# A change to a kernel

A Trainium2 kernel in raw Bass. Each change is traced through the code before it is run; then its result is given, and at the end why.

## The inputs

From the reference program:

~~~python
kernel_name = 'mk_vit_tower_postln_d1_tok_img768_r4_0e045a'
~~~

The reference program's inputs, by name, type and shape:

~~~text
x: float32 [64, 3, 224, 224]
L0_tok_W: float32 [192, 768]
L0_attn_log_slope: float32 [12]
L0_attn_Wq: float32 [192, 192]
L0_attn_Wk: float32 [192, 192]
L0_attn_Wv: float32 [192, 192]
L0_attn_Wo: float32 [192, 192]
L0_attn_Wg1: float32 [192, 16]
L0_attn_Wg2: float32 [16, 192]
L0_attn_ln_w: float32 [192]
L0_attn_ln_b: float32 [192]
L0_ffn_slots: float32 [64, 192]
L0_ffn_scale: float32 [64]
L0_ffn_fc1_weight: float32 [64, 192, 768]
L0_ffn_fc1_bias: float32 [64, 768]
L0_ffn_fc2_weight: float32 [64, 768, 192]
L0_ffn_fc2_bias: float32 [64, 192]
L0_ffn_norm_weight: float32 [192]
~~~

## The kernel

This version passes the check below. Parts that the changes do not touch are left out, as marked.

~~~python
from contextlib import ExitStack
import concourse.bass as bass
from concourse import mybir
F32 = mybir.dt.float32
F32R = mybir.dt.float32r
ALU = mybir.AluOpType
ACT = mybir.ActivationFunctionType
AX = mybir.AxisListType.X
NB, C_IN, IMG, PATCH = 64, 3, 224, 16
GRID = IMG // PATCH
TOK = GRID * GRID
T = TOK // 2
PT = 2 * TOK
NP = NB // 2
D = 192
KP = PATCH * PATCH * C_IN // 128
G = D // 2
H = 12
HD = D // H
HG = H // 2
S = 64
F = 768
# ... lines 23 to 30 stand in the diff
BANK = 512
EPS = 1e-5
ORDER = [(0, 0), (0, 1), (1, 0), (1, 1)]
UH = HG // 2
# ... lines 35 to 47 stand in the diff
            return ctx.enter_context(nc.sbuf_tensor(name, shape, F32))
        def sem(name):
            return ctx.enter_context(nc.semaphore(name))
        ps = ctx.enter_context(nc.psum_tensor("ps", [128, 8, BANK], F32))
        yT = sb("yT", [G + 1, 2, S, NB])
        ident = sb("ident", [128, 128])
        b2 = sb("b2", [128, D])
        region_at = nc.sbuf_base
        assert region_at % 32 == 0, region_at
        fence = sb("fence", [128, REGION])
        def placer(at):
            at = [at]
            def place(name, shape, dtype=F32):
                size = 4
                for n in shape[1:]:
                    size *= n
                t = nc.alloc_sbuf_tensor_at(name, shape, dtype, offset=at[0])
                at[0] += -(-size // 32) * 32
                assert at[0] <= region_at + 4 * fence.shape[1], (name, at[0] - region_at)
                return t
            return place
        place = placer(region_at)
        x_sb = place("x_sb", [128, KP, PT])
        xh, xl = place("xh", [128, KP, PT], F32R), place("xl", [128, KP, PT], F32R)
        wh, wl = place("wh", [128, KP, D], F32R), place("wl", [128, KP, D], F32R)
        pjh, pjl = place("pjh", [G, 3, 2, D], F32R), place("pjl", [G, 3, 2, D], F32R)
        hT = place("hT", [G, 2, PT])
        hTh, hTl = place("hTh", [G, 2, PT], F32R), place("hTl", [G, 2, PT], F32R)
        kT = place("kT", [G, 2, PT])
        kh, kl = place("kh", [G, 2, PT], F32R), place("kl", [G, 2, PT], F32R)
        qT, ql = place("qT", [G, 2, PT]), place("ql", [G, 2, PT])
        qh = place("qh", [G, 2, PT], F32R)
        qmh, qml = place("qmh", [G, 2, HG, PT], F32R), place("qml", [G, 2, HG, PT], F32R)
        qd = place("qd", [G, 2, 2, T])
        vpad = place("vpad", [T, 4, H * 32])
        dec = place("dec", [T, H, T])
        gt = place("gt", [G, 2, PT])
        kts = place("kts", [T, 2, D])
        state = place("state", [G, 4, G])
        wv = place("wv", [G, 2, D])
        p_sb = place("p_sb", [T, 2, UNITS, UH * T])
        place = placer(region_at + QM_AT)
        wst = place("wst", [128, KP, D])
        pst = place("pst", [G, 3, 2, D])
        wg1, wg2 = place("wg1", [16, D]), place("wg2", [16, D])
# ... lines 93 to 108 stand in the diff
        tok = t2
        h2 = sb("h2", [T, 4, D])
        xn = sb("xn", [T, 4, D])
        tokT = sb("tokT", [G, 2, PT])
        wo = sb("wo", [G, 2, D])
        slT = sb("slT", [G, 2, S])
        mask = sb("mask", [G, HG])
        slope, rslope = sb("slope", [T, H]), sb("rslope", [G, 2])
        left = sb("left", [T, 1])
        kdec = sb("kdec", [T, H])
        qdec = sb("qdec", [G, 2, T])
        lnw, lnb, nw = sb("lnw", [T, D]), sb("lnb", [T, D]), sb("nw", [T, D])
        slst = sb("slst", [S, 4])
        st1, mv1 = sb("st1", [T, 4, 6]), sb("mv1", [T, 4, 2])
        st2, mv2 = sb("st2", [T, 4, 6]), sb("mv2", [T, 4, 2])
        rstd1, rstd2, rr, ms = (sb(n, [T, 4]) for n in ("rstd1", "rstd2", "rr", "ms"))
        ss, nrm, invn = (sb(n, [T, 4]) for n in ("ss", "nrm", "invn"))
        expo = sb("expo", [128, 4, 4])
        ve = sb("ve", [128, 5, 4])
        Ls, Es, Dn = sb("Ls", [128, TOK]), sb("Es", [128, TOK]), sb("Dn", [128, TOK])
        lmx, lneg, lsum, lrec = (sb(n, [128, 1]) for n in ("lmx", "lneg", "lsum", "lrec"))
        DT = sb("DT", [T, 2, 128])
        Lc, Ec, Cn = (sb(n, [T, 4, S]) for n in ("Lc", "Ec", "Cn"))
        cmx, csum, crec = (sb(n, [T, 4]) for n in ("cmx", "csum", "crec"))
        ysb = sb("ysb", [128, D])
        warm = sb("warm", [1, 2])
        cst = sb("cst", [128, TOK])
        st3, mv3 = sb("st3", [T, 2, 4, 6]), sb("mv3", [T, 2, 4, 2])
        rstd3, nb3 = sb("rstd3", [T, 2, 4]), sb("nb3", [T, 2, 4])
        loaded, ident_st, mask_st, dist_st = sem("loaded"), sem("ident_st"), sem("mask_st"), sem("dist_st")
        expo_st = sem("expo_st")
        zeroed, dec_exp, dec_rdy = sem("zeroed"), sem("dec_exp"), sem("dec_rdy")
        wg_mm, wg_sb, wo_halved = sem("wg_mm"), sem("wg_sb"), sem("wo_halved")
        sl_st, slT_mm, slT_sb = sem("sl_st"), sem("slT_mm"), sem("slT_sb")
        x_loaded = sem("x_loaded")
        hT_mm, hT_sb = sem("hT_mm"), sem("hT_sb")
        xh_rdy, xl_rdy = sem("xh_rdy"), sem("xl_rdy")
# ... lines 146 to 148 left out
        qh_rdy, ql_rdy, qd_rdy = sem("qh_rdy"), sem("ql_rdy"), sem("qd_rdy")
        kt_mm, kts_rdy, s_mm, s_sb = sem("kt_mm"), sem("kts_rdy"), sem("s_mm"), sem("s_sb")
        w_split, tables = sem("w_split"), sem("tables")
        g_mm, g_sb = sem("g_mm"), sem("g_sb")
# ... lines 153 to 156 left out
        sc_mm, p_rdy = sem("sc_mm"), sem("p_rdy")
        pv_mm, og_sb = sem("pv_mm"), sem("og_sb")
# ... lines 159 to 163 left out
        ve1_rdy, ve2_rdy, ve3_rdy, ve4_rdy = (sem(n) for n in ("ve1_rdy", "ve2_rdy", "ve3_rdy", "ve4_rdy"))
# ... lines 165 to 175 left out
        w_loaded = [sem(f"w_loaded{n}") for n in range(RING)]
        ybuf_rdy, fc1_mm, gelu_rdy = sem("ybuf_rdy"), sem("fc1_mm"), sem("gelu_rdy")
        tr_mm, hgT_rdy, fc2_mm, y2st_rdy = (sem(n) for n in ("tr_mm", "hgT_rdy", "fc2_mm", "y2st_rdy"))
        y2_stored = [sem("y2_stored0"), sem("y2_stored1")]
        h2r_loaded = [sem(f"h2r_loaded{n}") for n in range(DEEP)]
        y2r_loaded = [sem(f"y2r_loaded{n}") for n in range(DEEP)]
        cbuf_loaded = [sem(f"cbuf_loaded{n}") for n in range(DEEP)]
# ... lines 183 to 189 stand in the diff
            step(2, True, True, True, False, True)
            with eng.Fori(3, NP - 1) as i:
                step(i, True, True, True, True, True)
            step(NP - 1, True, True, True, True, False)
            step(NP, False, True, True, True, False)
            step(NP + 1, False, False, True, True, False)
        def phase2(eng, step):
            for n in range(RING):
                step(n, n, 0)
# ... lines 199 to 204 stand in the diff
            with eng.Fori(1, NP // DEEP) as w:
                for n in range(DEEP):
                    step(DEEP * w + n, n, w)
        def at_start(w):
            return isinstance(w, int) and w == 0
        block = ctx.enter_context(nc.Block())
        @block.sync
        def _(sp):
            loads = [
                (wst[:, :, :], W), (pst[:, 0:2], Wqk), (wv[:, :, :], Wv), (wo[:, :, :], Wo), (wg1[:, :], Wg1T),
                (wg2[:, :], Wg2), (slope[:, :], log_slope.partition_broadcast(T)), (rslope[:, :], row_slope),
                (lnw[:, :], ln_w.partition_broadcast(T)), (lnb[:, :], ln_b.partition_broadcast(T)),
                (nw[:, :], norm_w.partition_broadcast(T)), (sl[:, :], slots), (slst[:, 3:4], scale),
                (b2[0:S, :], fc2b), (b2[S:128, :], fc2b),
            ]
            assert len(loads) == N_LOADS
            sp.dma_start(x_sb[:, :, :], xT[0]).then_inc(x_loaded, 16)
# ... lines 222 to 229 stand in the diff
                sp.dma_start(h2_dram[j], h2[:, :, :]).then_inc(h2_stored, 16)
            def store_comb(j):
                sp.wait_ge(cb_sb, j + 1)
                sp.dma_start(comb_dram[j], cst[:, :]).then_inc(comb_stored, 16)
            def load_x(i):
                sp.wait_ge(xl_rdy, KP * i)
                sp.dma_start(x_sb[:, :, :], xT[i]).then_inc(x_loaded, 16)
            load_x(1)
            def step(i, c, d):
                if c:
                    store_h2(i - 1)
                load_x(i + 2)
                if d:
                    store_comb(i - 2)
            step(0, False, False)
            step(1, True, False)
            with sp.Fori(2, NP - 2) as i:
# ... lines 247 to 268 stand in the diff
                if more:
                    load_weights(u + RING, n)
            with sp.Fori(0, TURNS - 1) as v:
# ... lines 272 to 298 stand in the diff
                      allow_small_or_imprecise_dtypes=True).then_inc(dist_st, 1)
            pool.wait_ge(dist_st, 1)
            pool.iota(steps[:, :], [[1, T]], base=0, channel_multiplier=0,
                      allow_small_or_imprecise_dtypes=True).then_inc(dist_st, 1)
            pool.wait_ge(dist_st, 2)
# ... lines 304 to 318 left out
            pool.tensor_tensor(slst[:, 1:2], slst[:, 0:1], expo[0:S, 1, 0:1], ALU.pow).then_inc(sl_st, 1)
# ... lines 320 to 323 left out
                               pattern=[[0, H], [1, T]], channel_multiplier=-1).then_inc(dec_rdy, 1)
            def split_x(i, chunks):
                for k in chunks:
                    pool.wait_ge(xh_rdy, 2 * i + k // (KP // 2) + 1)
                    pool.tensor_tensor(xl[:, k], x_sb[:, k], xh[:, k].bitcast(F32), ALU.subtract)\
# ... lines 329 to 334 stand in the diff
                    pool.wait_ge(qh_rdy, i + 1)
                    pool.tensor_tensor(ql[:, :, :], qT[:, :, :], qh[:, :, :].bitcast(F32), ALU.subtract)\
                        .then_inc(ql_rdy, 1)
                    pool.wait_ge(kh_rdy, i + 1)
                    pool.tensor_tensor(kl[:, :, :], kT[:, :, :], kh[:, :, :].bitcast(F32), ALU.subtract)\
                        .then_inc(kl_rdy, 1)
                if c:
                    second_norm(i - 1)
                if a:
                    for g in range(2):
                        pool.wait_ge(q_sb, 2 * i + g + 1)
                        pool.tensor_tensor(qd[:, g], qT[:, g].rearrange("p (a c m) -> p a c m", a=2, c=2)[:, :, 1],
                                           qdec[:, g].unsqueeze(1).to_broadcast([G, 2, T]), ALU.mult)\
# ... lines 348 to 358 stand in the diff
            def first_norm(j):
                pool.wait_ge(mv1_rdy, 4 * j + 4)
                pool.tensor_tensor(ve[0:T, 0], mv1[:, :, 1], expo[0:T, 3], ALU.add).then_inc(ve1_rdy, 1)
                pool.wait_ge(ve1_rdy, j + 1)
                pool.tensor_tensor(rstd1[:, :], ve[0:T, 0], expo[0:T, 0], ALU.pow).then_inc(rstd1_rdy, 1)
            def second_norm(j):
                pool.wait_ge(mv2_rdy, 4 * j + 4)
                pool.tensor_tensor(ve[0:T, 1], mv2[:, :, 1], expo[0:T, 3], ALU.add).then_inc(ve2_rdy, 1)
                pool.wait_ge(ve2_rdy, j + 1)
                pool.tensor_tensor(rstd2[:, :], ve[0:T, 1], expo[0:T, 0], ALU.pow).then_inc(rstd2_rdy, 1)
# ... lines 369 to 373 left out
                pool.tensor_tensor(ve[0:T, 2], ms[:, :], expo[0:T, 3], ALU.add).then_inc(ve3_rdy, 1)
                pool.wait_ge(ve3_rdy, j + 1)
                pool.tensor_tensor(rr[:, :], ve[0:T, 2], expo[0:T, 0], ALU.pow).then_inc(rr_rdy, 1)
            def tokens(j):
                pool.wait_ge(nrm_rdy, j + 1)
                pool.tensor_tensor(invn[:, :], nrm[:, :], expo[0:T, 0], ALU.pow).then_inc(invn_rdy, 1)
# ... lines 380 to 383 left out
            def dispatch_weights(j):
                pool.wait_ge(lmx_rdy, j + 1)
                pool.tensor_tensor(lneg[:, :], lmx[:, :], expo[:, 2, 0:1], ALU.mult).then_inc(lneg_rdy, 1)
                pool.wait_ge(lrec_rdy, j + 1)
                pool.tensor_tensor(Dn[:, :], Es[:, :], lrec[:, 0:1].to_broadcast([128, TOK]), ALU.mult).then_inc(Dn_rdy, 1)
            def combine_weights(j):
                pool.wait_ge(crec_rdy, j + 1)
                pool.tensor_tensor(Cn[:, :, :], Ec[:, :, :], crec[:, :].unsqueeze(2).to_broadcast([T, 4, S]),
                                   ALU.mult).then_inc(Cn_rdy, 1)
            phase1(pool, step)
            pool.wait_ge(yT_sb, 2 * NP)
            pool.wait_ge(zeroed, 3)
            def slot_step(u, n, v):
                if not (isinstance(u, int) and u < 2):
                    pool.wait_ge(fc1_mm, u - 1)
# ... lines 399 to 409 stand in the diff
                pool.wait_ge(ve4_rdy, p + 1)
                pool.tensor_tensor(rstd3[:, par], ve[0:T, 3 + par], expo[0:T, 0], ALU.pow).then_inc(rstd3_rdy, 1)
            def out_step(p, n, w):
                bias(p, n, w)
                if not (at_start(w) and n == 0):
                    out_rstd(p - 1, 1 - n % 2)
            phase3(pool, out_step)
            out_rstd(NP - 1, 1)
        @block.scalar
        def _(act):
            act.wait_ge(loaded, 16 * N_LOADS)
            act.wait_ge(dist_st, 4)
            for h in range(H):
                act.activation(dec[:, h, :], dist[:, :], ACT.Exp, scale=slope[:, h:h + 1]).then_inc(dec_exp, 1)
            act.activation(kdec[:, :], slope[:, :], ACT.Exp, scale=left[:, 0:1]).then_inc(tables, 1)
            for g in range(2):
                act.activation(qdec[:, g], steps[:, :], ACT.Exp, scale=rslope[:, g:g + 1]).then_inc(tables, 1)
# ... lines 427 to 430 left out
            def round_x(i, k):
                act.wait_ge(x_loaded, 16 * i + 16)
                c = slice(k * KP // 2, (k + 1) * KP // 2)
# ... lines 434 to 436 left out
            def step(i, a, c, d, d_before, more):
                if a:
                    act.wait_ge(hT_mm, 2 * i + 1)
# ... lines 440 to 445 left out
                if a:
                    act.wait_ge(hT_mm, 2 * i + 2)
# ... lines 448 to 454 left out
                if a:
# ... lines 456 to 471 left out
                    if c:
                        act.wait_ge(og_sb, 2 * i)
                    for g in range(2):
                        act.wait_ge(g_mm, 2 * i + g + 1)
                        act.activation(gt[:, g], ps[0:G, g, 0:PT], ACT.Tanh, scale=0.5).then_inc(g_sb, 1)
                    masked_queries(i, 1)
                if d:
                    act.wait_ge(lg_mm, i - 1)
                    act.activation(Ls[:, :], ps[:, 7, 0:TOK], ACT.Copy).then_inc(Ls_rdy, 1)
# ... lines 481 to 485 left out
            def dispatch(j, d_before):
                act.wait_ge(lneg_rdy, j + 1)
                act.wait_ge(Ls_rdy, j + 1)
                act.activation(Es[:, :], Ls[:, :], ACT.Exp, bias=lneg[:, 0:1], accum_out=lsum[:, 0:1])\
# ... lines 490 to 500 left out
                act.activation(cst[:, :], ps[:, 4, 0:TOK], ACT.Copy).then_inc(cb_sb, 1)
# ... lines 502 to 506 left out
            def masked_queries(i, g):
                for m in range(HG):
                    last = act.activation(qmh[:, g, m], qT[:, g], ACT.Identity, scale=mask[:, m:m + 1])
                last.then_inc(qmh_rdy, 1)
            phase1(act, step)
            def slot_step(u, n, v):
                act.wait_ge(fc1_mm, u + 1)
                act.activation(hg[:, :].rearrange("p (x f) -> p x f", x=2), ps[:, 0:2, 0:FH], ACT.Gelu)\
# ... lines 515 to 531 stand in the diff
            dve.memset(ident[:, :], 0.0).then_inc(ident_st, 1)
            dve.memset(mask[:, :], 1.0).then_inc(mask_st, 1)
            for n, e in enumerate((-0.5, 0.5, -1.0, EPS)):
                dve.memset(expo[:, n], e).then_inc(expo_st, 1)
            dve.memset(warm[:, :], 0.0).then_inc(zeroed, 1)
# ... lines 537 to 540 left out
            dve.tensor_tensor_reduce(out=slq[:, :], in0=sl[:, :], in1=sl[:, :], scale=1.0, scalar=0.0,
                                     op0=ALU.mult, op1=ALU.add, accum_out=slst[:, 0:1]).then_inc(sl_st, 1)
# ... lines 543 to 561 left out
            def statistics(j, x):
                dve.wait_ge(wo_mm, 2 * j + x + 1)
                for t in (2 * x, 2 * x + 1):
                    dve.bn_stats(st1[:, t, :], ps[0:T, 2 + x, (t % 2) * D:(t % 2) * D + D])
            def first_norm(j, d):
                dve.drain()
                for t in range(4):
                    dve.bn_aggr(mv1[:, t, :], st1[:, t, :]).then_inc(mv1_rdy, 1)
# ... lines 570 to 576 left out
            def residual(j):
                dve.wait_ge(rstd1_rdy, j + 1)
                for t in range(4):
                    dve.wait_ge(t1_rdy, 4 * j + t + 1)
                    dve.scalar_tensor_tensor(t2[0:T, t], t2[0:T, t], rstd1[:, t:t + 1], hb[0:T, t],
                                             ALU.mult, ALU.add).then_inc(t2_rdy, 1)
                for t in range(4):
                    dve.wait_ge(t2_rdy, 4 * j + t + 1)
                    dve.bn_stats(st2[:, t, :], t2[0:T, t])
                dve.drain()
                for t in range(4):
                    dve.bn_aggr(mv2[:, t, :], st2[:, t, :]).then_inc(mv2_rdy, 1)
# ... lines 589 to 596 left out
            def slot_tokens(j, d):
# ... lines 598 to 604 left out
                for t in range(4):
                    dve.wait_ge(xn_rdy, 4 * j + t + 1)
                    dve.tensor_tensor_reduce(out=tok[0:T, t], in0=xn[0:T, t], in1=xn[0:T, t], scale=1.0,
                                             scalar=0.0, op0=ALU.mult, op1=ALU.add,
# ... lines 609 to 611 left out
            def decay(i, k, units=range(UNITS)):
# ... lines 613 to 615 left out
                for u in units:
                    h0 = UNIT[u][0]
                    dve.wait_ge(sc_mm, 4 * UNITS * i + UNITS * k + u + 1)
                    src = ps[0:T, 2 + (UNITS * k + u) % SC_BANKS, 0:UH * T].rearrange("p (h n) -> p h n", h=UH)
# ... lines 620 to 626 left out
            def gated(i, g):
                dve.wait_ge(pv_mm, 4 * i + 2 * g + 2)
                dve.wait_ge(g_sb, 2 * i + g + 1)
                dve.scalar_tensor_tensor(og[:, g], gt[:, g], 1.0, ps[0:G, 5 + g, 0:PT],
                                         ALU.add, ALU.mult).then_inc(og_sb, 1)
            def maxima(j):
                dve.wait_ge(Ls_rdy, j + 1)
                dve.reduce_max(lmx[:, :], Ls[:, :], AX).then_inc(lmx_rdy, 1)
                dve.wait_ge(lt_mm, j + 1)
                lt = ps[0:T, 0, 0:256].rearrange("p (x s) -> p x s", s=S)
                dve.reduce_max(cmx[:, :], lt, AX).then_inc(cmx_rdy, 1)
                dve.wait_ge(cmx_rdy, j + 1)
                dve.tensor_tensor(Lc[:, :, :], lt, cmx[:, :].unsqueeze(2).to_broadcast([T, 4, S]),
                                  ALU.subtract).then_inc(Lc_rdy, 1)
            def sums(j):
                dve.wait_ge(Es_rdy, j + 1)
                dve.reciprocal(lrec[:, :], lsum[:, :]).then_inc(lrec_rdy, 1)
                dve.wait_ge(Ec_rdy, j + 1)
                dve.reduce_sum(csum[:, :], Ec[:, :, :], AX).then_inc(csum_rdy, 1)
# ... lines 646 to 651 stand in the diff
                    if a:
                        dve.wait_ge(hTh_rdy, 2 * i + g + 1)
                        dve.tensor_tensor(hTl[:, g], hT[:, g], hTh[:, g].bitcast(F32), ALU.subtract)\
                            .then_inc(hTl_rdy, 1)
                if c:
# ... lines 657 to 659 left out
                if a:
                    for x in range(2):
                        dve.wait_ge(ht_mm, 2 * i + x + 1)
                        dve.tensor_tensor(hb[:, 2 * x:2 * x + 2],
                                          ps[0:T, 5 + x, 0:2 * D].rearrange("p (t d) -> p t d", t=2),
                                          lnb[:, :].unsqueeze(1).to_broadcast([T, 2, D]), ALU.add)\
# ... lines 666 to 675 left out
                    masked_queries(1, range(UH, HG))
                    decay(i, 1, range(2))
                    dve.wait_ge(s_mm, i + 1)
                    dve.tensor_tensor(state[:, :, :].rearrange("p x (h d) -> p x h d", h=HG),
                                      ps[0:G, 6, 0:4 * G].rearrange("p (x h d) -> p x h d", x=4, h=HG),
# ... lines 681 to 691 stand in the diff
                if a:
                    decay(i, 3)
                    gated(i, 0)
                if c:
                    slot_tokens(i - 1, d)
                if a:
                    gated(i, 1)
            phase1(dve, step)
            def slot_step(u, n, v):
                par = n % 2
                dve.wait_ge(tr_mm, u + 1)
                dve.tensor_copy(hgT[:, :, :].rearrange("p (x j) b -> p x (j b)", x=2), ps[:, 2:4, 0:FH])\
                    .then_inc(hgT_rdy, 1)
                if not (isinstance(u, int) and u < 2):
                    dve.wait_ge(y2_stored[par], 16 * (RING // 2 * v + n // 2))
                dve.wait_ge(fc2_mm, u + 1)
                dve.tensor_copy(y2st[:, par], ps[:, 4 + par, 0:D]).then_inc(y2st_rdy, 1)
            phase2(dve, slot_step)
            def out_step(p, n, w):
# ... lines 711 to 725 stand in the diff
                if not (at_start(w) and n == 0):
                    shift(p - 1, 1 - par)
            def shift(p, par):
                dve.wait_ge(rstd3_rdy, p + 1)
                dve.scalar_tensor_tensor(nb3[:, par], mv3[:, par, :, 0], -1.0, rstd3[:, par],
                                         ALU.mult, ALU.mult).then_inc(nb3_rdy, 1)
            phase3(dve, out_step)
            shift(NP - 1, 1)
        @block.tensor
        def _(pe):
            pe.wait_ge(loaded, 16 * N_LOADS)
            pe.wait_ge(ident_st, 2)
            for k in range(2):
                mm = pe.matmul(ps[0:G, 0, k * D:(k + 1) * D], wg1[:, k * G:(k + 1) * G], wg2[:, :],
                               start=True, stop=True)
            mm.then_inc(wg_mm, 1)
# ... lines 742 to 753 left out
            def project(i, g, n, done):
                for k in range(2):
                    pe.wait_ge(hTl_rdy, 2 * i + k + 1)
                    c = slice(g * G, (g + 1) * G)
# ... lines 758 to 760 left out
            def project_out(j, x):
                pe.wait_ge(og_sb, 2 * j + 2)
                for t in (2 * x, 2 * x + 1):
                    for k in range(2):
                        mm = pe.matmul(ps[0:T, 2 + x, (t % 2) * D:(t % 2) * D + D],
                                       og[0:G, k, t * T:(t + 1) * T], wo[0:G, k], start=(k == 0), stop=(k == 1))
                mm.then_inc(wo_mm, 1)
            def embed(i, g, c):
                if c:
                    pe.wait_ge(g_sb, 2 * i - 1 + g)
                for k in range(KP):
                    if g == 0:
                        pe.wait_ge(xl_rdy, KP * i + k + 1)
                    c = slice(g * G, (g + 1) * G)
                    mm = product(ps[0:G, g, 0:PT], wh[:, k, c], wl[:, k, c], xh[:, k], xl[:, k],
                                 k == 0, k == KP - 1)
                mm.then_inc(hT_mm, 1)
            def scores(i, k, c):
# ... lines 779 to 782 left out
                for u, (h0, mt) in enumerate(UNIT):
                    unit = UNITS * k + u
                    if unit >= SC_BANKS:
                        pe.wait_ge(p_rdy, 4 * UNITS * i + unit - SC_BANKS + 1)
# ... lines 787 to 791 left out
                    n = slice(a * TOK + mt * T, a * TOK + mt * T + T)
                    h = slice(h0, h0 + UH)
                    product(ps[0:T, 2 + unit % SC_BANKS, 0:UH * T].rearrange("p (h n) -> p h n", h=UH),
                            kh[:, g, n], kl[:, g, n], qmh[:, g, h, n], qml[:, g, h, n],
                            True, True).then_inc(sc_mm, 1)
            def keys_turned(i):
                pe.wait_ge(hb_sb, 2 * i + 2)
                for a in range(2):
                    for g in range(2):
                        mm = pe.transpose(ps[0:T, 5, a * D + g * G:a * D + (g + 1) * G],
                                          kT[:, g, a * TOK:a * TOK + T], ident[0:G, 0:G])
# ... lines 803 to 813 left out
            def values(i, k):
                g, a = ORDER[k]
                pe.wait_ge(s_sb, i + 1)
                pe.wait_ge(qd_rdy, 2 * i + g + 1)
                pe.wait_ge(p_rdy, 4 * UNITS * i + UNITS * (k + 1))
                for mt in range(2):
                    out = [ps[32 * b:32 * b + 32, 5 + g, a * TOK + mt * T:a * TOK + mt * T + T]
# ... lines 821 to 849 left out
            def logits(j):
                pe.wait_ge(tokT_sb, j + 1)
                for k in range(2):
                    for a in range(2):
                        mm = pe.matmul(ps[64 * a:64 * a + 64, 7, 0:TOK], slT[:, k, :],
                                       tokT[0:G, k, a * TOK:(a + 1) * TOK], start=(k == 0), stop=(k == 1))
# ... lines 856 to 868 left out
                for k in range(2):
                    for a in range(2):
                        mm = pe.matmul(ps[64 * a:64 * a + 64, 7, 0:D], DT[:, k, 64 * a:64 * a + 64],
                                       xn[0:T, 2 * a + k], start=(k == 0), stop=(k == 1))
                mm.then_inc(y_mm, 1)
# ... lines 874 to 886 stand in the diff
                    if d:
                        pe.wait_ge(tokT_sb, i - 1)
                    for t in range(4):
                        for k in range(2):
                            mm = pe.transpose(ps[0:T, 5 + t // 2, (t % 2) * D + k * G:(t % 2) * D + (k + 1) * G],
# ... lines 892 to 909 left out
                    for g in range(2):
                        pe.wait_ge(k_sb, 2 * i + g + 1)
                        project(i, g, 2, g_mm)
                    keys_turned(i)
                    scores(i, 0, c)
                    states(i)
                if d:
                    if a:
                        pe.wait_ge(v_sb, 2 * i + 2)
# ... lines 919 to 924 stand in the diff
                if d:
                    logits_turned(i - 2)
                if a:
                    values(i, 0)
# ... lines 929 to 944 left out
            phase1(pe, step)
            pe.wait_ge(cb_sb, NP)
            def fc2_pair(u, n):
                pe.wait_ge(hgT_rdy, u + 1)
                if not (isinstance(u, int) and u < 2):
                    pe.wait_ge(y2st_rdy, u - 1)
                for k in range(FJ):
                    for s in range(2):
                        mm = pe.matmul(ps[64 * s:64 * s + 64, 4 + n % 2, 0:D], hgT[:, k, 64 * s:64 * s + 64],
                                       w2v[n][:, s, k], start=(k == 0), stop=(k == FJ - 1))
# ... lines 955 to 961 stand in the diff
                for x in range(2):
                    for k in range(2):
                        for s in range(2):
                            mm = pe.matmul(ps[64 * s:64 * s + 64, x, 0:FH], ybuf[0:G + k, n % 2, k, s],
                                           w1v[n][0:G + k, s, k, x * FH:(x + 1) * FH],
                                           start=(k == 0), stop=(k == 1))
                mm.then_inc(fc1_mm, 1)
                if not start:
                    fc2_pair(u - 1, (n - 1) % RING)
                pe.wait_ge(gelu_rdy, u + 1)
                if not start:
                    pe.wait_ge(hgT_rdy, u)
                for k in range(FJ):
                    mm = pe.transpose(ps[:, 2 + k // 3, (k % 3) * 128:(k % 3) * 128 + 128],
# ... lines 976 to 982 stand in the diff
                pe.wait_ge(cbuf_loaded[n], 16 * w + 16)
                pe.wait_ge(y2b_rdy, p + 1)
                if not (at_start(w) and n < 2):
                    pe.wait_ge(res_rdy, p - 1)
                for t in range(4):
                    a, k = t // 2, t % 2
                    mm = pe.matmul(ps[0:T, 2 * par + a, k * D:(k + 1) * D],
                                   cbuf[64 * a:64 * a + 64, n, k * T:(k + 1) * T],
                                   y2b[64 * a:64 * a + 64, par, :], start=True, stop=True)
# ... lines 992 to 994 left out
def kernel(**inputs):
    import numpy as np
    import concourse.bacc as bacc
    from concourse.bass_utils import run_bass_kernel_spmd
    g = {k: np.asarray(v) for k, v in inputs.items()}
    x = g["x"].reshape(NP, 2, C_IN, GRID, PATCH, GRID, PATCH).transpose(0, 4, 6, 2, 1, 3, 5)
    arrays = {
        "xT": x.reshape(NP, KP, 128, PT).transpose(0, 2, 1, 3),
        "W": g["L0_tok_W"].T.reshape(KP, 128, D).transpose(1, 0, 2),
        "Wqk": np.stack([g[f"L0_attn_W{n}"].reshape(2, G, D) for n in "qk"]).transpose(2, 0, 1, 3),
        "Wv": g["L0_attn_Wv"].reshape(2, G, D).transpose(1, 0, 2),
        "Wo": g["L0_attn_Wo"].reshape(2, G, D).transpose(1, 0, 2),
        "Wg1T": g["L0_attn_Wg1"].T,
        "Wg2": g["L0_attn_Wg2"],
        "log_slope": g["L0_attn_log_slope"],
        "row_slope": np.repeat(g["L0_attn_log_slope"], HD).reshape(2, G).T,
        "ln_w": g["L0_attn_ln_w"],
# ... lines 1012 to 1019 stand in the diff
    }
    nc = bacc.Bacc("TRN2", target_bir_lowering=False, num_devices=1)
    feed, aps = {}, []
    for name, a in arrays.items():
        feed[f"in_{name}"] = np.ascontiguousarray(a)
        aps.append(nc.dram_tensor(f"in_{name}", list(a.shape), F32, kind="ExternalInput").ap())
    out = nc.dram_tensor("out", [NB, TOK, D], F32, kind="ExternalOutput").ap()
    vit_tower(nc, *aps, out)
    r = run_bass_kernel_spmd(nc, [feed], core_ids=[0])
    return r.results[0]["out"]
~~~

## The check

Each version is built for the chip and then run in the instruction-level simulator with its race detector on. The run must end, and the outputs must be finite and agree with the reference within bounds. A version can fail by a data race, a semaphore race, a deadlock, NaN or inf, wrong values, a read of memory that it has not written, or a refusal by the build. The simulator fills memory that was never written with NaN and refuses most reads of bytes that still belong to an earlier tile.

## Change 1, to the kernel above

~~~diff
--- before.py
+++ after.py
@@ -23,8 +23,9 @@
 FH = F // 2
 FJ = F // 128
 NU = S // 2
-RING = 4
-TURNS = NU // RING
+RING = 6
+TURNS, REST = NU // RING, NU % RING
+assert RING % 2 == 0 and REST % 2 == 0
 DEEP = 4
 REGION = 35640
 QM_AT = 4 * (3 * KP * PT + 2 * KP * D + 6 * 2 * D + 9 * 2 * PT)
@@ -35,13 +36,12 @@
 UNIT = [(0, 0), (UH, 0), (0, 1), (UH, 1)]
 UNITS = len(UNIT)
 SC_BANKS = 3
-def vit_tower(nc, xT, W, Wqk, Wv, Wo, Wg1T, Wg2, log_slope, row_slope, ln_w, ln_b, slots, scale, fc1, fc1b, fc2, fc2b,
+def vit_tower(nc, xT, W, Wqk, Wv, Wo, Wg1T, Wg2, log_slope, row_slope, ln_w, ln_b, slots, scale, fc1, fc2, fc2b,
               norm_w, out):
     h2_dram = nc.dram_tensor("h2_dram", [NP, T, 4, D], F32, kind="Internal").ap()
     comb_dram = nc.dram_tensor("comb_dram", [NP, 128, TOK], F32, kind="Internal").ap()
     y2_dram = nc.dram_tensor("y2_dram", [S, 2, NP, D], F32, kind="Internal").ap()
     y2_rows = y2_dram.rearrange("(u s) a p d -> u (s a p) d", s=2)
-    y2_cols = y2_dram.rearrange("s a p d -> p a s d")
     out_v = out.rearrange("(p a) (c m) d -> p a m c d", a=2, c=2)
     with ExitStack() as ctx:
         def sb(name, shape):
@@ -93,16 +93,20 @@
         sl, slq = place("sl", [S, D]), place("slq", [S, D])
         dist, steps = place("dist", [T, T]), place("steps", [G, T])
         place = placer(region_at)
-        w1v = [place(f"w1v{n}", [128, 2, 2, F]) for n in range(RING)]
-        w2v = [place(f"w2v{n}", [128, 2, FJ, D]) for n in range(RING)]
+        w1v, w2v = [], []
+        for n in range(RING):
+            w1v.append(place(f"w1v{n}", [128, 2, 2, F]))
+            w2v.append(place(f"w2v{n}", [128, 2, FJ, D]))
         hg = place("hg", [128, F])
         hgT = place("hgT", [128, FJ, 128])
         y2st = place("y2st", [128, 2, D])
         ybuf = place("ybuf", [G + 1, 2, 2, 2, NB])
-        o_sb = place("o_sb", [T, 2, 4, D])
-        cbuf, y2r = place("cbuf", [128, DEEP, TOK]), place("y2r", [128, DEEP, D])
+        place = placer(region_at)
+        y2r = place("y2r", [128, NP, D])
+        place = placer(region_at + REST * 4 * (4 * F + 2 * FJ * D))
+        cbuf, h2r = place("cbuf", [128, DEEP, TOK]), place("h2r", [T, DEEP, 4, D])
         y2b = place("y2b", [128, 2, D])
-        res, h2r = place("res", [T, 2, 4, D]), place("h2r", [T, DEEP, 4, D])
+        res, o_sb = place("res", [T, DEEP, 4, D]), place("o_sb", [T, DEEP, 4, D])
         og = sb("og", [G, 2, PT])
         hb = sb("hb", [T, 4, D])
         t2 = sb("t2", [T, 4, D])
@@ -183,7 +187,7 @@
         y2b_rdy, cmb_mm, res_rdy = (sem(n) for n in ("y2b_rdy", "cmb_mm", "res_rdy"))
         mv3_rdy, rstd3_rdy = sem("mv3_rdy"), sem("rstd3_rdy")
         nb3_rdy, o_rdy = sem("nb3_rdy"), sem("o_rdy")
-        out_stored = [sem("out_stored0"), sem("out_stored1")]
+        out_stored = [sem(f"out_stored{n}") for n in range(DEEP)]
         def phase1(eng, step):
             step(0, True, False, False, False, True)
             step(1, True, True, False, False, True)
@@ -199,6 +203,8 @@
             with eng.Fori(1, TURNS) as v:
                 for n in range(RING):
                     step(RING * v + n, n, v)
+            for n in range(REST):
+                step(RING * TURNS + n, n, TURNS)
         def phase3(eng, step):
             for n in range(DEEP):
                 step(n, n, 0)
@@ -222,8 +228,7 @@
             for dst, src in loads:
                 sp.dma_start(dst, src).then_inc(loaded, 16)
             def load_weights(u, n):
-                sp.dma_start(w1v[n][0:G], fc1[u]).then_inc(w_loaded[n], 16)
-                sp.dma_start(w1v[n][G:G + 1, :, 1, :], fc1b[u]).then_inc(w_loaded[n], 16)
+                sp.dma_start(w1v[n][0:G + 1], fc1[u]).then_inc(w_loaded[n], 16)
                 sp.dma_start(w2v[n][:, :, :, :], fc2[u]).then_inc(w_loaded[n], 16)
             def store_h2(j):
                 sp.wait_ge(h2_rdy, 4 * j + 4)
@@ -247,22 +252,27 @@
                 step(i, True, True)
             store_h2(NP - 3)
             store_comb(NP - 4)
+            sp.wait_ge(hT_mm, 2 * NP)
+            load_weights(0, 0)
+            sp.wait_ge(g_mm, 2 * NP)
+            load_weights(1, 1)
             store_h2(NP - 2)
+            sp.wait_ge(sc_mm, 4 * UNITS * NP)
+            load_weights(2, 2)
             store_comb(NP - 3)
+            sp.wait_ge(qd_rdy, 2 * NP)
+            load_weights(3, 3)
+            load_weights(4, 4)
+            store_comb(NP - 2)
             sp.wait_ge(pv_mm, 4 * NP)
             sp.wait_ge(og_sb, 2 * NP)
-            for n in range(RING):
-                load_weights(n, n)
+            load_weights(5, 5)
             store_h2(NP - 1)
-            store_comb(NP - 2)
             store_comb(NP - 1)
             def load_comb(p, n):
                 sp.dma_start(cbuf[:, n], comb_dram[p]).then_inc(cbuf_loaded[n], 16)
             def load_h2(p, n):
                 sp.dma_start(h2r[:, n], h2_dram[p]).then_inc(h2r_loaded[n], 16)
-            def load_y2(p, n):
-                for a in range(2):
-                    sp.dma_start(y2r[64 * a:64 * a + 64, n, :], y2_cols[p, a]).then_inc(y2r_loaded[n], 16)
             def slot_step(u, n, more):
                 sp.wait_ge(y2st_rdy, u + 1)
                 sp.dma_start(y2_rows[u], y2st[:, n % 2, :]).then_inc(y2_stored[n % 2], 16)
@@ -272,27 +282,29 @@
                 for n in range(RING):
                     slot_step(RING * v + n, n, True)
             for n in range(RING):
-                slot_step(RING * (TURNS - 1) + n, n, False)
+                slot_step(RING * (TURNS - 1) + n, n, n < REST)
             sp.wait_ge(h2_stored, 16 * NP)
             sp.wait_ge(comb_stored, 16 * NP)
             for n in range(DEEP):
                 load_comb(n, n)
                 load_h2(n, n)
+            for n in range(REST):
+                slot_step(RING * TURNS + n, n, False)
             for par in range(2):
                 sp.wait_ge(y2_stored[par], 16 * NU // 2)
             for n in range(DEEP):
-                load_y2(n, n)
+                c = slice(n * NP // DEEP, (n + 1) * NP // DEEP)
+                for a in range(2):
+                    sp.dma_start(y2r[64 * a:64 * a + 64, c, :], y2_dram[:, a, c, :]).then_inc(y2r_loaded[n], 16)
             with sp.Fori(0, NP // DEEP - 1) as w:
                 for n in range(DEEP):
                     p = DEEP * w + n
-                    sp.wait_ge(y2b_rdy, p + 1)
-                    load_y2(p + DEEP, n)
                     sp.wait_ge(cmb_mm, p + 1)
                     load_comb(p + DEEP, n)
                     sp.wait_ge(res_rdy, p + 1)
                     load_h2(p + DEEP, n)
-            for par in range(2):
-                sp.wait_ge(out_stored[par], 32 * (NP // 2))
+            for n in range(DEEP):
+                sp.wait_ge(out_stored[n], 32 * (NP // DEEP))
         @block.gpsimd
         def _(pool):
             pool.iota(dist[:, :], [[1, T]], base=0, channel_multiplier=-1,
@@ -329,6 +341,9 @@
                         .then_inc(xl_rdy, 1)
             split_x(0, range(KP))
             def step(i, a, c, d, d_before, more):
+                if d and not a:
+                    dispatch_weights(i - 2)
+                    combine_weights(i - 2)
                 if c:
                     first_norm(i - 1)
                 if a:
@@ -348,11 +363,11 @@
                             .then_inc(qd_rdy, 1)
                 if more:
                     split_x(i + 1, range(KP // 2))
-                if d:
+                if d and a:
                     dispatch_weights(i - 2)
                 if more:
                     split_x(i + 1, range(KP // 2, KP))
-                if d:
+                if d and a:
                     combine_weights(i - 2)
                 if c:
                     tokens(i - 1)
@@ -399,11 +414,12 @@
                 src = yT[:, :, :, :].rearrange("p k (u s) b -> p k u s b", s=2)
                 pool.tensor_copy(ybuf[:, n % 2], src[:, :, u]).then_inc(ybuf_rdy, 1)
             phase2(pool, slot_step)
+            for n in range(DEEP):
+                pool.wait_ge(y2r_loaded[n], 32)
             def bias(p, n, w):
                 if not (at_start(w) and n < 2):
                     pool.wait_ge(cmb_mm, p - 1)
-                pool.wait_ge(y2r_loaded[n], 32 * w + 32)
-                pool.tensor_tensor(y2b[:, n % 2], y2r[:, n], b2[:, :], ALU.add).then_inc(y2b_rdy, 1)
+                pool.tensor_tensor(y2b[:, n % 2], y2r[:, p], b2[:, :], ALU.add).then_inc(y2b_rdy, 1)
             def out_rstd(p, par):
                 pool.wait_ge(mv3_rdy, 4 * p + 4)
                 pool.tensor_tensor(ve[0:T, 3 + par], mv3[:, par, :, 1], expo[0:T, 3], ALU.add).then_inc(ve4_rdy, 1)
@@ -515,17 +531,16 @@
                     .then_inc(gelu_rdy, 1)
             phase2(act, slot_step)
             def out_step(p, n, w):
-                par = n % 2
                 act.wait_ge(nb3_rdy, p + 1)
                 act.wait_ge(rstd3_rdy, p + 1)
-                if not (at_start(w) and n < 2):
-                    act.wait_ge(out_stored[par], 32 * (DEEP // 2 * w + n // 2))
-                for t in range(4):
-                    act.activation(o_sb[:, par, t], res[:, par, t], ACT.Identity,
-                                   bias=nb3[:, par, t:t + 1], scale=rstd3[:, par, t:t + 1]).then_inc(o_rdy, 1)
+                if not at_start(w):
+                    act.wait_ge(out_stored[n], 32 * w)
+                for t in range(4):
+                    act.activation(o_sb[:, n, t], res[:, n, t], ACT.Identity,
+                                   bias=nb3[:, n % 2, t:t + 1], scale=rstd3[:, n % 2, t:t + 1]).then_inc(o_rdy, 1)
                 act.wait_ge(o_rdy, 4 * p + 4)
                 for a in range(2):
-                    act.dma_start(out_v[p, a], o_sb[:, par, 2 * a:2 * a + 2]).then_inc(out_stored[par], 16)
+                    act.dma_start(out_v[p, a], o_sb[:, n, 2 * a:2 * a + 2]).then_inc(out_stored[n], 16)
             phase3(act, out_step)
         @block.vector
         def _(dve):
@@ -646,6 +661,9 @@
                 dve.wait_ge(csum_rdy, j + 1)
                 dve.reciprocal(crec[:, :], csum[:, :]).then_inc(crec_rdy, 1)
             def step(i, a, c, d, d_before, more):
+                if d and not a:
+                    maxima(i - 2)
+                    sums(i - 2)
                 for g in range(2):
                     if c and g == 0:
                         statistics(i - 1, 0)
@@ -681,11 +699,11 @@
                                       mask[:, :].unsqueeze(1).unsqueeze(3).to_broadcast([G, 4, HG, HD]),
                                       ALU.mult).then_inc(s_sb, 1)
                     decay(i, 1, range(2, UNITS))
-                if d:
+                if d and a:
                     maxima(i - 2)
                 if a:
                     decay(i, 2)
-                if d:
+                if d and a:
                     sums(i - 2)
                 if c:
                     second_norm(i - 1)
@@ -711,15 +729,15 @@
                 par = n % 2
                 dve.wait_ge(cmb_mm, p + 1)
                 dve.wait_ge(h2r_loaded[n], 16 * w + 16)
-                if not (at_start(w) and n < 2):
-                    dve.wait_ge(o_rdy, 4 * (p - 1))
-                dve.tensor_tensor(res[0:T, par].rearrange("p (x t) d -> p x (t d)", x=2),
+                if not at_start(w):
+                    dve.wait_ge(o_rdy, 4 * (p + 1 - DEEP))
+                dve.tensor_tensor(res[0:T, n].rearrange("p (x t) d -> p x (t d)", x=2),
                                   ps[0:T, 2 * par:2 * par + 2, 0:2 * D],
                                   h2r[:, n].rearrange("p (x t) d -> p x (t d)", x=2), ALU.add)\
                     .then_inc(res_rdy, 1)
                 dve.wait_ge(res_rdy, p + 1)
                 for t in range(4):
-                    dve.bn_stats(st3[:, par, t, :], res[0:T, par, t])
+                    dve.bn_stats(st3[:, par, t, :], res[0:T, n, t])
                 dve.drain()
                 for t in range(4):
                     dve.bn_aggr(mv3[:, par, t, :], st3[:, par, t, :]).then_inc(mv3_rdy, 1)
@@ -874,13 +892,15 @@
             def step(i, a, c, d, d_before, more):
                 if a:
                     embed(i, 0, c)
-                if c:
+                if a and c:
                     project_out(i - 1, 0)
                 if d:
+                    if c:
+                        pe.wait_ge(og_sb, 2 * i)
                     token_features(i - 2)
                 if a:
                     embed(i, 1, c)
-                if c:
+                if a and c:
                     project_out(i - 1, 1)
                 if a:
                     pe.wait_ge(hT_sb, 2 * i + 2)
@@ -919,6 +939,9 @@
                     else:
                         pe.wait_ge(yT_sb, 2 * i - 4)
                     logits(i - 2)
+                if c and not a:
+                    for x in range(2):
+                        project_out(i - 1, x)
                 if a:
                     scores(i, 1, c)
                     pe.wait_ge(g_sb, 2 * i + 2)
@@ -955,7 +978,7 @@
                 mm.then_inc(fc2_mm, 1)
             def slot_step(u, n, v):
                 start = isinstance(u, int) and u == 0
-                pe.wait_ge(w_loaded[n], 48 * v + 48)
+                pe.wait_ge(w_loaded[n], 32 * v + 32)
                 pe.wait_ge(ybuf_rdy, u + 1)
                 if not start:
                     pe.wait_ge(gelu_rdy, u)
@@ -976,7 +999,7 @@
                                       hg[:, 128 * k:128 * k + 128], ident[:, :])
                 mm.then_inc(tr_mm, 1)
             phase2(pe, slot_step)
-            fc2_pair(NU - 1, RING - 1)
+            fc2_pair(NU - 1, (NU - 1) % RING)
             pe.wait_ge(hgT_rdy, NU)
             def out_step(p, n, w):
                 par = n % 2
@@ -1012,8 +1035,10 @@
         "ln_b": g["L0_attn_ln_b"],
         "slots": g["L0_ffn_slots"],
         "scale": g["L0_ffn_scale"].reshape(S, 1),
-        "fc1": g["L0_ffn_fc1_weight"].reshape(NU, 2, 2, G, F).transpose(0, 3, 1, 2, 4),
-        "fc1b": g["L0_ffn_fc1_bias"].reshape(NU, 1, 2, F),
+        "fc1": np.concatenate([
+            g["L0_ffn_fc1_weight"].reshape(NU, 2, 2, G, F).transpose(0, 3, 1, 2, 4),
+            np.stack([np.zeros((NU, 1, 2, F), np.float32), g["L0_ffn_fc1_bias"].reshape(NU, 1, 2, F)], axis=3),
+        ], axis=1),
         "fc2": g["L0_ffn_fc2_weight"].reshape(NU, 2, FJ, 128, D).transpose(0, 3, 1, 2, 4),
         "fc2b": g["L0_ffn_fc2_bias"],
         "norm_w": g["L0_ffn_norm_weight"],
~~~

### Trace

1. The diff in order, with no judgement yet.
- Constants: `RING` 4→6, so `TURNS`=5 and `REST`=2.
- `fc1b` leaves the signature and `y2_cols` goes.
- Overlays: six interleaved weight slots; `y2r` becomes `[128, NP, D]` at the region start; `cbuf, h2r, y2b, res, o_sb` start after two slots, with `res` and `o_sb` DEEP=4 deep.
- `out_stored`: four semaphores.
- `phase2`: a two-unit tail.
- SP: one fc1 DMA, early weight loads behind `hT_mm`, `g_mm`, `sc_mm`, `qd_rdy`, `pv_mm`/`og_sb`, tail units, four bulk y2 loads, final waits.
- Pool and DVE: steps with `d and not a` run dispatch/maxima/sums first.
- Pool: waits for y2r once, then reads `y2r[:, p]`.
- ACT `out_step`: `res`/`o_sb` by n, `nb3`/`rstd3` by n%2.
- DVE `out_step`: `res` by n, and the `o_rdy` wait becomes `4 * (p + 1 - DEEP)`.
- PE: `project_out` moves in step 32, an `og_sb` wait is added, `w_loaded` counts by 32.
- Host: bias row packed into fc1.

2. Space. REGION is 35640·4 = 142560 B. One slot is 12288 + 9216 = 21504 B, and six are 129024. hg ends at 132096, hgT at 135168, y2st at 136704, ybuf at 138752. This fits. Phase 3 places y2r at 0–24576. From 43008: cbuf to 46144, h2r to 58432, y2b to 59968, res to 72256, o_sb to 84544. That lies inside slots 2 and 3, and none of it meets y2r.

3. Do the early weight loads overwrite live phase 1 data?
- Slot 0 (0–21504) covers x_sb, xh and part of xl. `hT_mm` 64 means every embed matmul has finished.
- Slot 1 (to 43008) covers xl, wh, wl, pjh and part of pjl. The g projection is the last printed user of pj, and the Trainium skill's TensorE page says matmuls start and complete in program order, so `g_mm` 64 covers it.
- Slot 2 (to 64512) covers hT through kl. `sc_mm` 4·4·32 = 512 is the final score product.
- Slots 3 and 4 (to 107520) cover kl's end, qT, ql, qh, qmh and part of qml. `qd_rdy` 64 adds the pool's read of qT.
- Slot 5 (to 129024) covers qml's end, qd, vpad, dec, gt and part of kts. `pv_mm` 128 and `og_sb` 64 cover these.

ybuf now lies over p_sb. Pool waits `yT_sb` 2·NP, which follows later PE work than values(31). No fault is found in the overlay.

4. Can SP's waits form a cycle? `store_comb(29)` sits behind `sc_mm` 512. The next cst, for j=30, is written in step 32, and the scores of step 31 do not need it. `store_h2(30)` comes before h2(31) is needed. No cycle appears.

5. fc1 packing. Weights are (NU,G,2,2,F). The bias stack at axis 3 gives (NU,1,2,2,F) with zeros at k=0 and bias at k=1. Joined, this is (NU,97,2,2,F), matching `w1v[n][0:G + 1]`. Two DMAs of 16 make 32, and PE waits `32 * v + 32`.

6. Ring counts. The loop v=0..3 handles units 0–23 and loads 6–29. Units 24 and 25 load 30 and 31 into slots 0 and 1. The tail waits 32·5+32 = 192, and slot 0 gets six loads (0, 6, 12, 18, 24, 30) of 32, which is 192. DVE at u=30 waits `y2_stored[0]` 16·15 = 240, which is units 0..28 even. The last `fc2_pair(31, 1)` uses slot 1 and bank 5, and DVE reads 4+1. These agree.

7. Phase 3 loads. cbuf and h2r overwrite slot 2 after `y2st_rdy` 30, hence after unit 26. y2r overwrites slots 0 and 1 after both `y2_stored` reach 256, hence after unit 31. Pool waits 32 on each of the four `y2r_loaded`. `y2_dram[:, a, c, :]` is [64,8,192], equal to its destination.

8. The tail of phase 1. At step 32 DVE begins with maxima(30), needing `Ls_rdy` and `lt_mm`. PE runs token_features(30), logits(30), project_out(31), logits_turned(30), and project_out waits only for `og_sb`. statistics(31) comes afterwards. Who makes tokT and whether ACT touches step c work lies in omitted lines; the printed ones show no cycle.

9. Phase 3 `res`. DVE at p writes `res[n]`, last read by ACT at p-4. `4 * (p + 1 - DEEP)` = 4(p-3) is exactly o of p-4 complete. At p=4 it waits 4. `o_sb[n]` waits `out_stored[n]` 32w, two DMAs of 16 per turn. Both close.

10. The old DVE wait was `o_rdy` 4(p-1), so ACT had finished p-2 before DVE went on at p. What else leaned on it? `nb3`, `rstd3`, `mv3` and `st3` still have two parities.
- `mv3[par]` at p: its pool reader for p-2 precedes `rstd3_rdy` p-1, which DVE waited in shift(p-2) during out_step(p-1). Closed.
- `rstd3[:, par]`: pool writes it in `out_rstd(p, par)` after `mv3_rdy` 4p+4 and its own `ve4_rdy`. ACT reads it for p-2 as `scale=rstd3[:, n % 2, t:t + 1]`.

11. Run p=2 by hand. ACT out_step(0) reads `rstd3[:, 0]` and `nb3[:, 0]` once `nb3_rdy` is 1. DVE out_step(1) does shift(0), which raises `nb3_rdy` to 1. DVE out_step(2) waits `cmb_mm` 3 and `h2r_loaded[2]` 16; w=0 skips `o_rdy` entirely. It raises `mv3_rdy` to 12. Pool then writes `rstd3[:, 0]` for p=2. Its earlier waits are `cmb_mm` 2 from bias(3), y2r and mv3. PE's gate is `res_rdy`, set by DVE; SP's reloads wait on `cmb_mm` and `res_rdy`. None of these comes from ACT. So pool's write and ACT's four reads for p=0 have no order.

12. The same for `nb3`. DVE shift(2) runs in out_step(3), again w=0 with no `o_rdy` wait. It waits `rstd3_rdy` 3 and writes `nb3[:, 0]` while ACT may still read p=0's values. In a middle trip, p=9: shift(8) follows an `o_rdy` wait of 4·6=24, so ACT has finished through 5, but `nb3[:, 0]` was last used for 6, which needs 28. At p=31 the wait is 112, through 27, while shift(30) overwrites what 28 reads. The gap persists on every turn.

13. Weighing. Memory layout, ring counts and packing hold as printed. The widened `res` ring loosens the only wait that held pool and DVE behind ACT, while `rstd3` and `nb3` keep two slots. The missing order exists on every schedule; the values need not come out wrong, but a race detector should object, first on `rstd3[:, 0]` or `nb3[:, 0]` around p=2. The forecast is a data race.

Verdict before the run: it fails with a data race (chance of passing: 5 in 100).

### Result

The version failed with a data race.

~~~text
RaceCondition: Single-core race (core 0)
WRITE(rstd3) without proper synchronization with prior op READ(rstd3) which is Activation instruction #1296, but this WRITE is only synchronized with Activation instructions through #1295.
Prior Instruction I-1372 : ACT Activation wait:S[rstd3_rdy]>=1 out=[dt.float32@o_sb_104_set:[[3072, 98], [1, 192]]] in=[dt.float32@res_103_set:[[3072, 98], [1, 192]], dt.float32@nb3_set:[[8, 98], [1, 1]], dt.float32@rstd3_set:[[8, 98], [1, 1]], 0] func=ActivationFunctionType.Identity  update:S[o_rdy]++1
Current Instruction I-851 :  PL TensorTensor wait:S[ve4_rdy]>=3 out=[dt.float32@rstd3_set:[[8, 98], [1, 4]]] in=[dt.float32@ve_set+12:[[20, 98], [1, 4]], dt.float32@expo_set:[[16, 98], [1, 4]]] op=AluOpType.pow  update:S[rstd3_rdy]++1
~~~

## Trying a fix

Step 11 found this: I-851, waiting `ve4_rdy` 3, writes `rstd3[:, 0]` for p=2; I-1372 (`rstd3_rdy` 1), Activation #1296, reads p=0's. Pool's ordering stops at #1295. Giving `rstd3` and step 12's `nb3` DEEP slots fits the loosened `o_rdy` wait and preserves the deeper ring.

~~~diff
--- before.py
+++ after.py
@@ -139,5 +139,5 @@
         cst = sb("cst", [128, TOK])
         st3, mv3 = sb("st3", [T, 2, 4, 6]), sb("mv3", [T, 2, 4, 2])
-        rstd3, nb3 = sb("rstd3", [T, 2, 4]), sb("nb3", [T, 2, 4])
+        rstd3, nb3 = sb("rstd3", [T, DEEP, 4]), sb("nb3", [T, DEEP, 4])
         loaded, ident_st, mask_st, dist_st = sem("loaded"), sem("ident_st"), sem("mask_st"), sem("dist_st")
         expo_st = sem("expo_st")
@@ -421,15 +421,16 @@
                     pool.wait_ge(cmb_mm, p - 1)
                 pool.tensor_tensor(y2b[:, n % 2], y2r[:, p], b2[:, :], ALU.add).then_inc(y2b_rdy, 1)
-            def out_rstd(p, par):
+            def out_rstd(p, n):
+                par = n % 2
                 pool.wait_ge(mv3_rdy, 4 * p + 4)
                 pool.tensor_tensor(ve[0:T, 3 + par], mv3[:, par, :, 1], expo[0:T, 3], ALU.add).then_inc(ve4_rdy, 1)
                 pool.wait_ge(ve4_rdy, p + 1)
-                pool.tensor_tensor(rstd3[:, par], ve[0:T, 3 + par], expo[0:T, 0], ALU.pow).then_inc(rstd3_rdy, 1)
+                pool.tensor_tensor(rstd3[:, n], ve[0:T, 3 + par], expo[0:T, 0], ALU.pow).then_inc(rstd3_rdy, 1)
             def out_step(p, n, w):
                 bias(p, n, w)
                 if not (at_start(w) and n == 0):
-                    out_rstd(p - 1, 1 - n % 2)
+                    out_rstd(p - 1, (n - 1) % DEEP)
             phase3(pool, out_step)
-            out_rstd(NP - 1, 1)
+            out_rstd(NP - 1, DEEP - 1)
         @block.scalar
         def _(act):
@@ -538,5 +539,5 @@
                 for t in range(4):
                     act.activation(o_sb[:, n, t], res[:, n, t], ACT.Identity,
-                                   bias=nb3[:, n % 2, t:t + 1], scale=rstd3[:, n % 2, t:t + 1]).then_inc(o_rdy, 1)
+                                   bias=nb3[:, n, t:t + 1], scale=rstd3[:, n, t:t + 1]).then_inc(o_rdy, 1)
                 act.wait_ge(o_rdy, 4 * p + 4)
                 for a in range(2):
@@ -743,11 +744,12 @@
                     dve.bn_aggr(mv3[:, par, t, :], st3[:, par, t, :]).then_inc(mv3_rdy, 1)
                 if not (at_start(w) and n == 0):
-                    shift(p - 1, 1 - par)
-            def shift(p, par):
+                    shift(p - 1, (n - 1) % DEEP)
+            def shift(p, n):
+                par = n % 2
                 dve.wait_ge(rstd3_rdy, p + 1)
-                dve.scalar_tensor_tensor(nb3[:, par], mv3[:, par, :, 0], -1.0, rstd3[:, par],
+                dve.scalar_tensor_tensor(nb3[:, n], mv3[:, par, :, 0], -1.0, rstd3[:, n],
                                          ALU.mult, ALU.mult).then_inc(nb3_rdy, 1)
             phase3(dve, out_step)
-            shift(NP - 1, 1)
+            shift(NP - 1, DEEP - 1)
         @block.tensor
         def _(pe):
~~~

The first turn uses four fresh slots. Later, DVE at p waits `o_rdy` 4(p-3), so ACT has finished p-4 before `mv3_rdy` lets pool rewrite its `rstd3` slot; `shift(p)` follows the same wait. `mv3`, `st3` and `ve` keep two slots, ordered through `rstd3_rdy` and DVE's own drain. The cost is 64 bytes per partition, about 3 KiB below the usable limit by the printed allocations. A later hidden race is the remaining risk, though a pass is likely. Chance of passing: 88 in 100.

The patched version passed the check.

The pass confirms that the `rstd3` race is gone and that nothing it hid fails the check; no chip ran this version. The patch cures the fault and keeps the four-deep `res` and `o_sb` with no new wait, for 64 bytes per partition. The `nb3` half was not tested alone.

## Why change 1 failed

The rule comes from the code: a slot reused after k trips needs its reader of k trips earlier finished. Before the change, `dve.wait_ge(o_rdy, 4 * (p - 1))` gave that for two slots; the loosened wait gives it for four.

The Trainium skill's overview calls unsynchronised access by independent engines a real hazard, so a chip could normalise one step with another step's statistics; whether it would was not run.

The trace in hindsight. Steps 10 to 12 decided it, and step 11 named the reported pair. The recount agrees: `mv3_rdy` 12 and `cmb_mm` 2 in step 11; 24 against a needed 28 at p=9, and 112 (through 27) at p=31 in step 12.

Step 12's second fault, `nb3`, was not reported by the failing run; the patched version removes it with four slots. Its pass also agrees, in the simulator, with the closings of steps 2 to 9, whose overlay, ring counts and waits it keeps. Step 8 rested partly on left-out lines, as it said.

To carry over. When a buffer ring is deepened and the wait guarding it is loosened to match, list every other buffer which that wait also protected, and check that each has at least as many slots as the new distance or is ordered in some other way.
